# DLRM/CIN tower kernel in raw Bass: ordering of the PSUM bank `misc` between the tensor and scalar engines around the first chunk

A Trainium2 kernel in raw Bass, reviewed for correctness before it was run.

## The reference

~~~python
import numpy as np
import jax
import jax.numpy as jnp
def _softmax(x, axis=-1):
    return jax.nn.softmax(x, axis=axis)
def _gelu(x):
    return jax.nn.gelu(x, approximate=True)
def _silu(x):
    return jax.nn.silu(x)
def _sigmoid(x):
    return jax.nn.sigmoid(x)
def _layernorm(x, axis=-1, eps=1e-05):
    m = jnp.mean(x, axis=axis, keepdims=True)
    v = jnp.var(x, axis=axis, keepdims=True)
    return (x - m) / jnp.sqrt(v + eps)
def _scatter_add(tgt, idx, src, axis=0):
    return tgt.at[idx].add(src)
def _segment_sum(src, seg, n):
    return jax.ops.segment_sum(src, seg, n)
kernel_name = 'mk_dlrm_tower_d1_rec_r8_1a7abc'
def setup_inputs(seed: int=0):
    np.random.seed(seed)
    _w = jnp.asarray
    def _rec_inputs():
        import jax
        import jax.numpy as jnp
        _tk = jax.random.key(seed)
        dense_ctx = jax.random.normal(jax.random.fold_in(_tk, 190), (512, 16), jnp.float32)
        ids = jnp.stack([jax.random.randint(jax.random.fold_in(_tk, 200 + f), (512,), 0, v, jnp.int32) for f, v in enumerate([12500, 12500, 1250, 1250, 1000, 1000, 1250, 125000, 12500, 1250, 1250, 1000, 1250, 1250, 125000, 1000, 12500, 1250, 1250, 125000, 125000, 1250, 12500, 12500, 125000, 12500, 12500, 12500, 1250, 125000, 12500, 125000, 1000, 1000, 125000, 1250, 125000, 125000, 12500])], axis=1)
        tbl_0 = 0.05 * jax.random.normal(jax.random.fold_in(_tk, 500 + 0), (12500, 16), jnp.float32)
        tbl_1 = 0.05 * jax.random.normal(jax.random.fold_in(_tk, 500 + 1), (12500, 16), jnp.float32)
        tbl_2 = 0.05 * jax.random.normal(jax.random.fold_in(_tk, 500 + 2), (1250, 16), jnp.float32)
        tbl_3 = 0.05 * jax.random.normal(jax.random.fold_in(_tk, 500 + 3), (1250, 16), jnp.float32)
        tbl_4 = 0.05 * jax.random.normal(jax.random.fold_in(_tk, 500 + 4), (1000, 16), jnp.float32)
        tbl_5 = 0.05 * jax.random.normal(jax.random.fold_in(_tk, 500 + 5), (1000, 16), jnp.float32)
        tbl_6 = 0.05 * jax.random.normal(jax.random.fold_in(_tk, 500 + 6), (1250, 16), jnp.float32)
        tbl_7 = 0.05 * jax.random.normal(jax.random.fold_in(_tk, 500 + 7), (125000, 16), jnp.float32)
        tbl_8 = 0.05 * jax.random.normal(jax.random.fold_in(_tk, 500 + 8), (12500, 16), jnp.float32)
        tbl_9 = 0.05 * jax.random.normal(jax.random.fold_in(_tk, 500 + 9), (1250, 16), jnp.float32)
        tbl_10 = 0.05 * jax.random.normal(jax.random.fold_in(_tk, 500 + 10), (1250, 16), jnp.float32)
        tbl_11 = 0.05 * jax.random.normal(jax.random.fold_in(_tk, 500 + 11), (1000, 16), jnp.float32)
        tbl_12 = 0.05 * jax.random.normal(jax.random.fold_in(_tk, 500 + 12), (1250, 16), jnp.float32)
        tbl_13 = 0.05 * jax.random.normal(jax.random.fold_in(_tk, 500 + 13), (1250, 16), jnp.float32)
        tbl_14 = 0.05 * jax.random.normal(jax.random.fold_in(_tk, 500 + 14), (125000, 16), jnp.float32)
        tbl_15 = 0.05 * jax.random.normal(jax.random.fold_in(_tk, 500 + 15), (1000, 16), jnp.float32)
        tbl_16 = 0.05 * jax.random.normal(jax.random.fold_in(_tk, 500 + 16), (12500, 16), jnp.float32)
        tbl_17 = 0.05 * jax.random.normal(jax.random.fold_in(_tk, 500 + 17), (1250, 16), jnp.float32)
        tbl_18 = 0.05 * jax.random.normal(jax.random.fold_in(_tk, 500 + 18), (1250, 16), jnp.float32)
        tbl_19 = 0.05 * jax.random.normal(jax.random.fold_in(_tk, 500 + 19), (125000, 16), jnp.float32)
        tbl_20 = 0.05 * jax.random.normal(jax.random.fold_in(_tk, 500 + 20), (125000, 16), jnp.float32)
        tbl_21 = 0.05 * jax.random.normal(jax.random.fold_in(_tk, 500 + 21), (1250, 16), jnp.float32)
        tbl_22 = 0.05 * jax.random.normal(jax.random.fold_in(_tk, 500 + 22), (12500, 16), jnp.float32)
        tbl_23 = 0.05 * jax.random.normal(jax.random.fold_in(_tk, 500 + 23), (12500, 16), jnp.float32)
        tbl_24 = 0.05 * jax.random.normal(jax.random.fold_in(_tk, 500 + 24), (125000, 16), jnp.float32)
        tbl_25 = 0.05 * jax.random.normal(jax.random.fold_in(_tk, 500 + 25), (12500, 16), jnp.float32)
        tbl_26 = 0.05 * jax.random.normal(jax.random.fold_in(_tk, 500 + 26), (12500, 16), jnp.float32)
        tbl_27 = 0.05 * jax.random.normal(jax.random.fold_in(_tk, 500 + 27), (12500, 16), jnp.float32)
        tbl_28 = 0.05 * jax.random.normal(jax.random.fold_in(_tk, 500 + 28), (1250, 16), jnp.float32)
        tbl_29 = 0.05 * jax.random.normal(jax.random.fold_in(_tk, 500 + 29), (125000, 16), jnp.float32)
        tbl_30 = 0.05 * jax.random.normal(jax.random.fold_in(_tk, 500 + 30), (12500, 16), jnp.float32)
        tbl_31 = 0.05 * jax.random.normal(jax.random.fold_in(_tk, 500 + 31), (125000, 16), jnp.float32)
        tbl_32 = 0.05 * jax.random.normal(jax.random.fold_in(_tk, 500 + 32), (1000, 16), jnp.float32)
        tbl_33 = 0.05 * jax.random.normal(jax.random.fold_in(_tk, 500 + 33), (1000, 16), jnp.float32)
        tbl_34 = 0.05 * jax.random.normal(jax.random.fold_in(_tk, 500 + 34), (125000, 16), jnp.float32)
        tbl_35 = 0.05 * jax.random.normal(jax.random.fold_in(_tk, 500 + 35), (1250, 16), jnp.float32)
        tbl_36 = 0.05 * jax.random.normal(jax.random.fold_in(_tk, 500 + 36), (125000, 16), jnp.float32)
        tbl_37 = 0.05 * jax.random.normal(jax.random.fold_in(_tk, 500 + 37), (125000, 16), jnp.float32)
        tbl_38 = 0.05 * jax.random.normal(jax.random.fold_in(_tk, 500 + 38), (12500, 16), jnp.float32)
        _rk = jax.random.fold_in(_tk, 7)
        W_top1 = 0.05 * jax.random.normal(jax.random.fold_in(_tk, 801), (400, 512), jnp.float32)
        W_top2 = 0.0441942 * jax.random.normal(jax.random.fold_in(_tk, 802), (512, 256), jnp.float32)
        W_top3 = 0.0625 * jax.random.normal(jax.random.fold_in(_tk, 803), (256, 1), jnp.float32)
        b_top1 = jnp.zeros((512,), jnp.float32)
        b_top2 = jnp.zeros((256,), jnp.float32)
        return (dense_ctx, ids, tbl_0, tbl_1, tbl_2, tbl_3, tbl_4, tbl_5, tbl_6, tbl_7, tbl_8, tbl_9, tbl_10, tbl_11, tbl_12, tbl_13, tbl_14, tbl_15, tbl_16, tbl_17, tbl_18, tbl_19, tbl_20, tbl_21, tbl_22, tbl_23, tbl_24, tbl_25, tbl_26, tbl_27, tbl_28, tbl_29, tbl_30, tbl_31, tbl_32, tbl_33, tbl_34, tbl_35, tbl_36, tbl_37, tbl_38, W_top1, b_top1, W_top2, b_top2, W_top3)
    dense_ctx, ids, tbl_0, tbl_1, tbl_2, tbl_3, tbl_4, tbl_5, tbl_6, tbl_7, tbl_8, tbl_9, tbl_10, tbl_11, tbl_12, tbl_13, tbl_14, tbl_15, tbl_16, tbl_17, tbl_18, tbl_19, tbl_20, tbl_21, tbl_22, tbl_23, tbl_24, tbl_25, tbl_26, tbl_27, tbl_28, tbl_29, tbl_30, tbl_31, tbl_32, tbl_33, tbl_34, tbl_35, tbl_36, tbl_37, tbl_38, W_top1, b_top1, W_top2, b_top2, W_top3 = _rec_inputs()
    def _L0_rec_setup():
        import jax, jax.numpy as jnp
        import numpy as np
        B, F0, D = (512, 39, 16)
        CIN = [128, 128, 128]
        def _cin_layer(X0, Xi, W, b):
            H = W.shape[0]
            F0_, Fi = (X0.shape[1], Xi.shape[1])
            Wr = W.reshape(H, F0_, Fi)
            return jnp.einsum('hjk,bjd,bkd->bhd', Wr, X0, Xi) + b[None, :, None]
        key = jax.random.key(seed)
        ks = jax.random.split(key, 4)
        x = jax.random.normal(ks[0], (B, F0, D), dtype=jnp.float32)
        fields = [F0] + CIN
        inp = {'embedded_features': x}
        for i in range(len(CIN)):
            cin = F0 * fields[i]
            cout = fields[i + 1]
            kw = jax.random.fold_in(ks[1], i)
            inp[f'W{i}'] = jax.random.normal(kw, (cout, cin), dtype=jnp.float32) / np.sqrt(cin)
            inp[f'b{i}'] = jnp.zeros((cout,), dtype=jnp.float32)
        return inp
    _L0_rec_all = _L0_rec_setup()
    _L0_rec_in = {k: v for k, v in _L0_rec_all.items() if k in ('W0', 'b0', 'W1', 'b1', 'W2', 'b2')}
    del _L0_rec_all
    return {'dense_ctx': dense_ctx, 'ids': ids, 'tbl_0': tbl_0, 'tbl_1': tbl_1, 'tbl_2': tbl_2, 'tbl_3': tbl_3, 'tbl_4': tbl_4, 'tbl_5': tbl_5, 'tbl_6': tbl_6, 'tbl_7': tbl_7, 'tbl_8': tbl_8, 'tbl_9': tbl_9, 'tbl_10': tbl_10, 'tbl_11': tbl_11, 'tbl_12': tbl_12, 'tbl_13': tbl_13, 'tbl_14': tbl_14, 'tbl_15': tbl_15, 'tbl_16': tbl_16, 'tbl_17': tbl_17, 'tbl_18': tbl_18, 'tbl_19': tbl_19, 'tbl_20': tbl_20, 'tbl_21': tbl_21, 'tbl_22': tbl_22, 'tbl_23': tbl_23, 'tbl_24': tbl_24, 'tbl_25': tbl_25, 'tbl_26': tbl_26, 'tbl_27': tbl_27, 'tbl_28': tbl_28, 'tbl_29': tbl_29, 'tbl_30': tbl_30, 'tbl_31': tbl_31, 'tbl_32': tbl_32, 'tbl_33': tbl_33, 'tbl_34': tbl_34, 'tbl_35': tbl_35, 'tbl_36': tbl_36, 'tbl_37': tbl_37, 'tbl_38': tbl_38, 'W_top1': W_top1, 'b_top1': b_top1, 'W_top2': W_top2, 'b_top2': b_top2, 'W_top3': W_top3, 'L0_rec_W0': _L0_rec_in['W0'], 'L0_rec_b0': _L0_rec_in['b0'], 'L0_rec_W1': _L0_rec_in['W1'], 'L0_rec_b1': _L0_rec_in['b1'], 'L0_rec_W2': _L0_rec_in['W2'], 'L0_rec_b2': _L0_rec_in['b2']}
def reference(dense_ctx, ids, tbl_0, tbl_1, tbl_2, tbl_3, tbl_4, tbl_5, tbl_6, tbl_7, tbl_8, tbl_9, tbl_10, tbl_11, tbl_12, tbl_13, tbl_14, tbl_15, tbl_16, tbl_17, tbl_18, tbl_19, tbl_20, tbl_21, tbl_22, tbl_23, tbl_24, tbl_25, tbl_26, tbl_27, tbl_28, tbl_29, tbl_30, tbl_31, tbl_32, tbl_33, tbl_34, tbl_35, tbl_36, tbl_37, tbl_38, W_top1, b_top1, W_top2, b_top2, W_top3, L0_rec_W0, L0_rec_b0, L0_rec_W1, L0_rec_b1, L0_rec_W2, L0_rec_b2):
    import jax
    import jax.numpy as jnp
    def _L0_rec_ref(embedded_features, W0, b0, W1, b1, W2, b2):
        import jax, jax.numpy as jnp
        import numpy as np
        B, F0, D = (512, 39, 16)
        CIN = [128, 128, 128]
        def _cin_layer(X0, Xi, W, b):
            H = W.shape[0]
            F0_, Fi = (X0.shape[1], Xi.shape[1])
            Wr = W.reshape(H, F0_, Fi)
            return jnp.einsum('hjk,bjd,bkd->bhd', Wr, X0, Xi) + b[None, :, None]
        X0 = embedded_features
        Ws = [(W0, b0), (W1, b1), (W2, b2)]
        Xi = X0
        res = []
        for W, b in Ws:
            Xi = _cin_layer(X0, Xi, W, b)
            res.append(Xi.sum(axis=2))
        return jnp.concatenate(res, axis=1)
    e = jnp.stack([tbl_0[ids[:, 0]], tbl_1[ids[:, 1]], tbl_2[ids[:, 2]], tbl_3[ids[:, 3]], tbl_4[ids[:, 4]], tbl_5[ids[:, 5]], tbl_6[ids[:, 6]], tbl_7[ids[:, 7]], tbl_8[ids[:, 8]], tbl_9[ids[:, 9]], tbl_10[ids[:, 10]], tbl_11[ids[:, 11]], tbl_12[ids[:, 12]], tbl_13[ids[:, 13]], tbl_14[ids[:, 14]], tbl_15[ids[:, 15]], tbl_16[ids[:, 16]], tbl_17[ids[:, 17]], tbl_18[ids[:, 18]], tbl_19[ids[:, 19]], tbl_20[ids[:, 20]], tbl_21[ids[:, 21]], tbl_22[ids[:, 22]], tbl_23[ids[:, 23]], tbl_24[ids[:, 24]], tbl_25[ids[:, 25]], tbl_26[ids[:, 26]], tbl_27[ids[:, 27]], tbl_28[ids[:, 28]], tbl_29[ids[:, 29]], tbl_30[ids[:, 30]], tbl_31[ids[:, 31]], tbl_32[ids[:, 32]], tbl_33[ids[:, 33]], tbl_34[ids[:, 34]], tbl_35[ids[:, 35]], tbl_36[ids[:, 36]], tbl_37[ids[:, 37]], tbl_38[ids[:, 38]]], axis=1)
    z = _L0_rec_ref(e, L0_rec_W0, L0_rec_b0, L0_rec_W1, L0_rec_b1, L0_rec_W2, L0_rec_b2)
    z = z.reshape(z.shape[0], -1)
    h = jnp.concatenate([z, dense_ctx], axis=1)
    h = jnp.maximum(h @ W_top1 + b_top1, 0.0)
    h = jnp.maximum(h @ W_top2 + b_top2, 0.0)
    y = h @ W_top3
    return y
_drawn_inputs = setup_inputs
def setup_inputs(seed=0):
    import zlib
    import numpy as np
    out = dict(_drawn_inputs(seed))
    spreads = {'b_top1': (0.0, 0.1),
     'b_top2': (0.0, 0.1),
     'L0_rec_b0': (0.0, 0.1),
     'L0_rec_b1': (0.0, 0.1),
     'L0_rec_b2': (0.0, 0.1)}
    factors = {'tbl_0': 8.0,
     'tbl_1': 6.044,
     'tbl_2': 5.394,
     'tbl_3': 6.985,
     'tbl_4': 8.0,
     'tbl_5': 8.0,
     'tbl_6': 8.0,
     'tbl_7': 6.726,
     'tbl_8': 8.0,
     'tbl_9': 8.0,
     'tbl_10': 8.0,
     'tbl_11': 7.367,
     'tbl_12': 8.0,
     'tbl_13': 8.0,
     'tbl_14': 4.554,
     'tbl_15': 5.588,
     'tbl_16': 8.0,
     'tbl_17': 8.0,
     'tbl_18': 8.0,
     'tbl_19': 5.905,
     'tbl_20': 7.37,
     'tbl_21': 8.0,
     'tbl_22': 8.0,
     'tbl_23': 8.0,
     'tbl_24': 8.0,
     'tbl_25': 7.112,
     'tbl_26': 6.147,
     'tbl_27': 8.0,
     'tbl_28': 8.0,
     'tbl_29': 8.0,
     'tbl_30': 6.398,
     'tbl_31': 6.661,
     'tbl_32': 8.0,
     'tbl_33': 6.108,
     'tbl_34': 8.0,
     'tbl_35': 7.383,
     'tbl_36': 8.0,
     'tbl_37': 6.614,
     'tbl_38': 8.0,
     'L0_rec_W0': 3.207}
    for name, (base, spread) in spreads.items():
        noise = np.random.default_rng([zlib.crc32(name.encode()), seed]).standard_normal(out[name].shape)
        drawn = base * np.exp(spread * noise) if base else spread * noise
        out[name] = jnp.asarray(drawn.astype(out[name].dtype))
    for name, factor in factors.items():
        out[name] = (out[name] * factor).astype(out[name].dtype)
    return out
~~~

## The kernel before

This version failed with a data race:

~~~text
PsumBankConflict: PSUM bank conflict (core 0): PE WRITE(misc) and the earlier Activation READ(misc) both use PSUM bank 1, partitions 0-31, and nothing orders them: the earlier instruction is Activation instruction #41 and engine PE is only synchronized with Activation instructions through #40. Two engines may not access one 2048-byte PSUM bank within the same 32-partition quadrant at the same time, reads included and whether or not their bytes overlap (here partitions 0-127 on Activation and 0-127 on PE): the bank is one single-ported RAM per partition and the hardware does not arbitrate. On trn2 the NEFF runs to completion and NRT reports TRAINIUM_NC_ERROR_TYPE_PSUM_COLLISION (NRT_EXEC_COMPLETED_WITH_ERR, code 1004), a colliding read can return corrupted data and a colliding Activation or DVE write is mostly dropped; measured for every pairing of a PE write, an Activation read or write and a DVE read or write in one block, clean across quadrants and across banks. Order the two with a semaphore wait, or put them on different banks. (neuron-cc's scheduler fences such pairs, in a pass concourse does not run; Tile serializes the accesses to each PSUM bank.)
Prior Instruction I-3762 : ACT Activation wait:S[x0t_done]>=2 out=[dt.float32@x0t_set+160:[[640, 128], [40, 4], [1, 39]]] in=[dt.float32@misc_set:[[512, 128], [1, 156]], 0, 1, 0] func=ActivationFunctionType.Copy  update:S[x0t_ready]++1
[cut]
~~~

~~~python
from contextlib import ExitStack
import numpy as np
import concourse.bass as bass
from concourse import mybir
F32 = mybir.dt.float32
F32R = mybir.dt.float32r
I32 = mybir.dt.int32
U32 = mybir.dt.uint32
ALU = mybir.AluOpType
ACT = mybir.ActivationFunctionType
AX = mybir.AxisListType
P = 128
B, F, D, H = 512, 39, 16, 128
FI, FO = 4, -(-F // 4)
FP = FI * FO
F1 = F + 1
CB = P // FI
COLS = CB * D
CHUNKS = B // CB
GB = P // D
GROUPS = CB // GB
R0 = F + 1
K0 = 3 * R0
T0 = (F // 2 + 1 + 2) // 3
COPIES = -(-(2 * R0 + F + 3 * T0) // F)
TURNS = -(-(K0 + 3 * (T0 - 1)) // F)
HID1, HID2, DENSE = 512, 256, 16
XT = 4
W1_PARTS = 3
C_FI, C_B, C_MASK = 0, FI, FI + CB
C_ID = C_MASK + GB
C_ALL = C_ID + P
JB = 4
OWNERS = "ADADAADADA"
BLOCKS = len(OWNERS)
HALF = BLOCKS // 2
NA, ND = OWNERS.count("A"), OWNERS.count("D")
NA0, ND0 = OWNERS[:HALF].count("A"), OWNERS[:HALF].count("D")
YA, YD = 4, 2
assert NA * GROUPS % YA == 0 and ND * GROUPS % YD == 0 and JB * BLOCKS >= F > JB * (BLOCKS - 1)
CHAINS = 2
STEPS = JB * ND
S_HALF = JB * NA0
S_CHAIN = F - STEPS
S_SUM = S_CHAIN + CHAINS
SLOTS = S_SUM + 1
L0_TILES, L0_PRODS = 4, 2
L0_AFTER = ((0, 3), (0, 8), (1, 3), (1, 8), (2, 3), (2, 8), (3, 1))
L0_AFTER_0 = ((1, 3), (1, 6), (1, 9), (2, 2), (2, 5), (2, 8), (3, 1))
L0_REST = {3: (0,), 4: (1,), 5: (2,), 6: (3,), 7: (4,), 8: (5, 6)}
LAY_1, X0T_1 = 6, 9
LAY_AFTER, X0T_AFTER, G_AFTER = (1, 1), (2, 1), 6
DIAG_AFTER = {0: 0, 2: 1, 4: 2, 6: 3}
def lay_group(prev):
    return 0 if prev else 1
def fields_of(q):
    return range(JB * q, min(JB * q + JB, F))
def slot_of(q):
    return JB * OWNERS[:q].count("A")
def uses_before(i, ring, x):
    if i >= ring:
        return T0 * x + i - ring + 1
    return 0 if isinstance(x, int) and x == 0 else T0 * (x - 1) + range(i, T0, ring)[-1] + 1
def wait_done(engine, semaphore, count):
    if not (isinstance(count, int) and count <= 0):
        engine.wait_ge(semaphore, count)
def build(nc, a):
    ctx = ExitStack()
    with ctx:
        def sb(name, shape, dt=F32):
            return ctx.enter_context(nc.sbuf_tensor(name, shape, dt))
        def ps(name, shape=(P, 512), dt=F32):
            return ctx.enter_context(nc.psum_tensor(name, list(shape), dt))
        def sem(name):
            return ctx.enter_context(nc.semaphore(name))
        const = sb("const", [P, C_ALL])
        rows = sb("rows", [P, CHUNKS, FO], I32)
        first_row = sb("first_row", [P, FO], I32)
        emb = sb("emb", [P, 2, FO * D])
        wide = sb("wide", [P, D, FP])
        x0 = sb("x0", [FP, COLS])
        x0t = sb("x0t", [P, XT, GROUPS * F1])
        w0 = sb("w0", [K0, T0, H])
        w1h = sb("w1h", [P, F * H], F32R)
        w1l = sb("w1l", [P, F * H], F32R)
        w2 = sb("w2", [P, F, H])
        x0a = sb("x0a", [K0, COLS])
        tiles = sb("tiles", [K0, L0_TILES, COLS])
        prod0 = sb("prod0", [K0, L0_PRODS, COLS])
        x1 = sb("x1", [P, COLS])
        x1h = sb("x1h", [P, COLS], F32R)
        x1l = sb("x1l", [P, COLS], F32R)
        prods = sb("prods", [P, H, SLOTS])
        b1 = sb("b1", [P, H])
        chain = sb("chain", [P, CHAINS, H])
        x2t = sb("x2t", [P, GROUPS, H])
        diag = sb("diag", [P, 2, GB, F1])
        gram = sb("gram", [P, F1, B])
        z = sb("z", [P, 2, B])
        wt3 = sb("wt3", [P, HID2 // P])
        bias = sb("bias", [P, 2])
        bias2d = sb("bias2d", [P, 1])
        bt1 = sb("bt1", [P, HID1 // P])
        bt2 = sb("bt2", [P, HID2 // P])
        y = sb("y", [1, B])
        w0ab = gram[0:K0, 0:4, :].rearrange("p j b -> p (j b)")[:, 0:2 * T0 * H].rearrange("p (i n) -> p i n", i=2)
        x0w, x0w_a = gram[:, 8, 0:TURNS * F], gram[:, 9, 0:K0]
        assert FP == R0
        first_a = gram[0:K0, 10, 0:P]
        first_prods = gram[0:K0, 12:14, :].rearrange("p j b -> p (j b)")[:, 0:T0 * P].rearrange("p (i n) -> p i n", i=T0)
        after = prods[:, :, :].rearrange("p h s -> p (h s)")
        assert SLOTS * H >= 2 * HID1 + HID1 // P * HID2
        wt1 = after[:, 0:2 * HID1].rearrange("p (i n) -> p i n", i=2)
        wt2 = after[:, 2 * HID1:2 * HID1 + HID1 // P * HID2].rearrange("p (i n) -> p i n", i=HID1 // P)
        wt1_0, wt1d, dense = x1[:, :], x0a[0:DENSE, :], tiles[0:DENSE, 0, :]
        h1, h2 = gram[:, 0:4, :], gram[:, 4:6, :]
        scratch = nc.dram_tensor("x0_rows", (CHUNKS, COPIES * F, COLS), F32, kind="Internal").ap()
        acc0, misc = ps("acc0"), ps("misc")
        ya = [ps(f"ya{i}") for i in range(YA)]
        yd = [ps(f"yd{i}") for i in range(YD)]
        ids_in, const_in, w0_in, w2_in = (sem(n) for n in ("ids_in", "const_in", "w0_in", "w2_in"))
        w1_in = [sem(f"w1_in{i}") for i in range(W1_PARTS)]
        first_x0, first_turned, first_x0w = sem("first_x0"), sem("first_turned"), sem("first_x0w")
        first_picked, first_a_ready, first_prod = sem("first_picked"), sem("first_a_ready"), sem("first_prod")
        first_l0, first_x1, first_x1h, first_x1l = sem("first_l0"), sem("first_x1"), sem("first_x1h"), sem("first_x1l")
        bias_in, mlp0_in, mlp_in, out_done = sem("bias_in"), sem("mlp0_in"), sem("mlp_in"), sem("out_done")
        gathered = [sem(f"gathered{i}") for i in range(2)]
        tile_in = [sem(f"tile_in{i}") for i in range(L0_TILES)]
        bias2d_ready = sem("bias2d_ready")
        w0_ready = sem("w0_ready")
        w1h_ready, w1_split = sem("w1h_ready"), sem("w1_split")
        rows_ready = sem("rows_ready")
        ones_ready = sem("ones_ready")
        wide_ready = sem("wide_ready")
        lay_done, x0_ready = sem("lay_done"), sem("x0_ready")
        scratch_in = sem("scratch_in")
        x0a_in = sem("x0a_in")
        prod0_ready, l0_done = sem("prod0_ready"), sem("l0_done")
        x1_ready = sem("x1_ready")
        x1h_front, x1h_back = sem("x1h_front"), sem("x1h_back")
        x1_front, x1_back = sem("x1_front"), sem("x1_back")
        z_sums = sem("z_sums")
        ya_ready, yd_ready = sem("ya_ready"), sem("yd_ready")
        ya_used, yd_used = sem("ya_used"), sem("yd_used")
        sums_done = sem("sums_done")
        x0t_done, x0t_ready = sem("x0t_done"), sem("x0t_ready")
        diag_ready = sem("diag_ready")
        g_done, g_ready = sem("g_done"), sem("g_ready")
        tail_mm, tail_act = sem("tail_mm"), sem("tail_act")
        FIRST, REST = slice(0, P), slice(P, COLS)
        FRONT, BACK = slice(0, (GROUPS - 1) * P), slice((GROUPS - 1) * P, COLS)
        def chunk_rows(c):
            return scratch[bass.ds(c, 1), :, :].rearrange("c r n -> (c r) n")
        def turned(c):
            return x0t[:, bass.ds(c & (XT - 1), 1), :].rearrange("p c n -> p (c n)")
        w1_raw = w2[:, :, :].rearrange("p j h -> p (j h)")
        def w1_part(i):
            return slice(i * F // W1_PARTS * H, (i + 1) * F // W1_PARTS * H)
        def layer0_cols(x):
            return REST if isinstance(x, int) and x == 0 else slice(0, COLS)
        def multiply0(engine, x, i):
            if i == 0:
                engine.wait_ge(x0a_in, 3 * 16 * (x + 1))
            slot = i % L0_TILES
            engine.wait_ge(tile_in[slot], 16 * (x * len(range(slot, T0, L0_TILES)) + i // L0_TILES + 1))
            wait_done(engine, l0_done, uses_before(i, L0_PRODS, x))
            cols = layer0_cols(x)
            engine.tensor_tensor(prod0[:, i % L0_PRODS, cols], tiles[:, slot, cols], x0a[:, cols],
                                 ALU.mult).then_inc(prod0_ready, 1)
        hid, hid2 = (acc0, ya[0], ya[1], ya[2]), (yd[1], ya[3])
        block = ctx.enter_context(nc.Block())
        @block.sync
        def _(sp):
            def load_layer0(x):
                ready, free = 16 * (x + 1), T0 * x
                if not isinstance(x, int):
                    free = sp.to_reg(free)
                sp.wait_ge(scratch_in, ready)
                wait_done(sp, prod0_ready, free)
                for u in range(3):
                    sp.dma_start(x0a[u * R0:(u + 1) * R0, :], chunk_rows(x)[0:R0, :]).then_inc(x0a_in, 16)
                for i in range(T0):
                    wait_done(sp, prod0_ready, uses_before(i, L0_TILES, x))
                    sp.dma_start(tiles[:, i % L0_TILES, :],
                                 chunk_rows(x)[3 * i:3 * i + K0, :]).then_inc(tile_in[i % L0_TILES], 16)
            sp.dma_start(rows[:, :, :], a["ids"]).then_inc(ids_in, 16)
            sp.dma_start(first_row[:, :], a["first_row"]).then_inc(ids_in, 16)
            sp.dma_start(const[:, :], a["const"]).then_inc(const_in, 16)
            sp.dma_start(w0ab, a["w0ab"]).then_inc(w0_in, 16)
            for i, name in enumerate(("b0", "b2")):
                sp.dma_start(bias[:, i:i + 1], a[name].rearrange("(p o) -> p o", o=1)).then_inc(bias_in, 16)
            sp.dma_start(b1[:, :], a["b1"].rearrange("(o h) -> o h", o=1).to_broadcast([P, H])
                         ).then_inc(bias_in, 16)
            for i in range(W1_PARTS):
                sp.dma_start(w1_raw[:, w1_part(i)], a["w1"].rearrange("p j h -> p (j h)")[:, w1_part(i)]
                             ).then_inc(w1_in[i], 16)
            sp.wait_ge(x0_ready, 1)
            sp.dma_start(chunk_rows(0).rearrange("(u j) n -> j u n", u=COPIES),
                         x0[0:F, :].rearrange("p (u n) -> p u n", u=1).to_broadcast([F, COPIES, COLS]),
                         ).then_inc(scratch_in, 16)
            load_layer0(0)
            load_layer0(1)
            sp.wait_ge(w1_split, W1_PARTS)
            sp.dma_start(w2[:, :, :], a["w2"]).then_inc(w2_in, 16)
            with sp.Fori(2, CHUNKS) as x:
                load_layer0(x)
            sp.dma_start(wt3[:, :], a["w_top3"]).then_inc(mlp_in, 16)
            sp.dma_start(bt1[:, :], a["b_top1"]).then_inc(mlp_in, 16)
            sp.dma_start(bt2[:, :], a["b_top2"]).then_inc(mlp_in, 16)
            sp.wait_ge(prod0_ready, T0 * CHUNKS)
            sp.dma_start(wt1d, a["W_top1"][3 * H:, :]).then_inc(mlp0_in, 16)
            sp.dma_start(dense, a["dense_t"]).then_inc(mlp0_in, 16)
            sp.wait_ge(x1_back, CHUNKS)
            sp.wait_ge(z_sums, CHUNKS)
            sp.dma_start(wt1_0, a["W_top1"][0:H, :]).then_inc(mlp0_in, 16)
            sp.wait_ge(sums_done, 2 * GROUPS * CHUNKS)
            sp.dma_start(wt1, a["W_top1"][H:3 * H, :].rearrange("(i p) n -> p i n", p=P)).then_inc(mlp_in, 16)
            sp.dma_start(wt2, a["W_top2"].rearrange("(i p) n -> p i n", p=P)).then_inc(mlp_in, 16)
            sp.wait_ge(tail_act, 8)
            sp.dma_start(a["out"].rearrange("b o -> o b"), y[:, :]).then_inc(out_done, 16)
            sp.wait_ge(out_done, 16)
        @block.gpsimd
        def _(pool):
            def gather(c, fo_range):
                wait_done(pool, wide_ready, c - 1)
                for fo in fo_range:
                    pool.indirect_dma_start(
                        emb[:, c % 2, fo * D:(fo + 1) * D], None, a["tables"],
                        bass.IndirectOffsetOnAxis(ap=rows[:, c, fo:fo + 1].bitcast(U32), axis=0),
                    ).then_inc(gathered[c % 2], 16)
            def widen(c):
                pool.wait_ge(gathered[c % 2], 16 * FO * (c // 2 + 1))
                if c:
                    pool.wait_ge(lay_done, c)
                e = emb[:, c % 2, :].rearrange("p (f d o) -> p d f o", d=D, o=1).to_broadcast([P, D, FO, FI])
                mask = const[:, C_FI:C_FI + FI].rearrange("p (d f o) -> p d f o", d=1, f=1)
                pool.tensor_tensor(wide[:, :, :].rearrange("p d (f o) -> p d f o", o=FI), e,
                                   mask.to_broadcast([P, D, FO, FI]), ALU.mult).then_inc(wide_ready, 1)
            def block_diagonal(c, g):
                n = GROUPS * c + g
                pool.wait_ge(x0t_ready, c + 1)
                wait_done(pool, g_done, n - 1)
                row = x0t[:, c % XT, g * F1:(g + 1) * F1].rearrange("p (o j) -> p o j", o=1)
                mask = const[:, C_MASK:C_MASK + GB].rearrange("p (b o) -> p b o", o=1)
                pool.tensor_tensor(diag[:, n % 2, :, :], row.to_broadcast([P, GB, F1]),
                                   mask.to_broadcast([P, GB, F1]), ALU.mult).then_inc(diag_ready, 1)
            pool.wait_ge(ids_in, 2 * 16)
            base = first_row[:, :].rearrange("p (o f) -> p o f", o=1).to_broadcast([P, CHUNKS, FO])
            pool.tensor_tensor(rows[:, :, :], rows[:, :, :], base, ALU.add).then_inc(rows_ready, 1)
            pool.wait_ge(rows_ready, 1)
            gather(0, range(FO))
            gather(1, range(1))
            pool.memset(x0t[:, :, :].rearrange("p c (g j) -> p (c g) j", j=F1)[:, :, F:F1], 1.0).then_inc(ones_ready, 1)
            pool.wait_ge(const_in, 16)
            pool.wait_ge(ones_ready, 1)
            widen(0)
            gather(1, range(1, FO))
            gather(2, range(2))
            widen(1)
            gather(2, range(2, 6))
            multiply0(pool, 1, 0)
            gather(2, range(6, 8))
            multiply0(pool, 1, 1)
            block_diagonal(0, 0)
            gather(2, range(8, FO))
            multiply0(pool, 1, 2)
            multiply0(pool, 1, 3)
            widen(2)
            block_diagonal(0, 1)
            multiply0(pool, 1, 4)
            gather(3, range(1))
            multiply0(pool, 1, 5)
            gather(3, range(1, 2))
            multiply0(pool, 1, 6)
            block_diagonal(0, 2)
            gather(3, range(2, 6))
            block_diagonal(0, 3)
            gather(3, range(6, FO))
            for c in range(1, CHUNKS):
                if c + 2 < CHUNKS:
                    widen(c + 2)
                for i in range(T0):
                    if c + 1 < CHUNKS:
                        multiply0(pool, c + 1, i)
                    if i in DIAG_AFTER:
                        block_diagonal(c, DIAG_AFTER[i])
                    if c + 3 < CHUNKS and 2 * i < FO:
                        gather(c + 3, range(2 * i, 2 * i + 2))
        @block.tensor
        def _(pe):
            def lay_out(c):
                pe.wait_ge(wide_ready, c + 1)
                for d in range(D):
                    mm = pe.matmul(misc[0:FP, d * CB:(d + 1) * CB], wide[:, d, :], const[:, C_B:C_B + CB],
                                   start=True, stop=True)
                mm.then_inc(lay_done, 1)
            def turn_x0(c):
                for g in range(GROUPS):
                    mm = pe.transpose(misc[:, g * F:(g + 1) * F], x0[0:F, g * P:(g + 1) * P],
                                      const[0:F, C_ID:C_ID + F])
                mm.then_inc(x0t_done, 1)
            def layer0(x, i):
                pe.wait_ge(prod0_ready, T0 * x + i + 1)
                if i == 0:
                    wait_done(pe, x1_ready, x)
                cols = layer0_cols(x)
                pe.matmul(acc0[:, cols], w0[:, i, :], prod0[:, i % L0_PRODS, cols],
                          start=(i == 0), stop=(i == T0 - 1)).then_inc(l0_done, 1)
            def gram_group(n, g):
                pe.wait_ge(sums_done, 2 * n + 2)
                pe.wait_ge(diag_ready, n + 1)
                wait_done(pe, g_ready, n)
                pe.matmul(misc[:, 0:GB * F1], x2t[:, g, :],
                          diag[:, g % 2, :, :].rearrange("p b j -> p (b j)"),
                          start=True, stop=True).then_inc(g_done, 1)
            def layer1_block(n, g, q):
                k = OWNERS[:q].count(OWNERS[q])
                if OWNERS[q] == "A":
                    out, ready = ya[(NA * g + k) % YA], ya_ready
                    wait_done(pe, ya_used, NA * n + k - YA + 1)
                else:
                    out, ready = yd[(ND * g + k) % YD], yd_ready
                    wait_done(pe, yd_used, JB * (ND * n + k - YD + 1))
                fields = fields_of(q)
                cols = slice(fields[0] * H, (fields[-1] + 1) * H)
                xs, out = slice(g * P, (g + 1) * P), out[:, 0:len(fields) * H]
                pe.matmul(out, x1h[:, xs], w1h[:, cols], start=True, stop=False)
                pe.matmul(out, x1h[:, xs], w1l[:, cols], start=False, stop=False)
                pe.matmul(out, x1l[:, xs], w1h[:, cols], start=False, stop=True).then_inc(ready, 1)
            def chunk(c, prev, nxt, lay):
                l0_after, late = L0_AFTER if prev else L0_AFTER_0, lay_group(prev)
                lay_after = LAY_AFTER[0] + late, LAY_AFTER[1]
                x0t_after = X0T_AFTER[0] + late, X0T_AFTER[1]
                for g in range(0 if prev else 1, GROUPS):
                    if g == (0 if prev else 1):
                        pe.wait_ge(x1_front, c + 1)
                    if g == GROUPS - 1:
                        pe.wait_ge(x1_back, c + 1)
                    for q in range(BLOCKS):
                        if lay and (g, q) == x0t_after:
                            pe.wait_ge(x0_ready, c + 3)
                            wait_done(pe, g_ready, GROUPS * c + x0t_after[0] - 1)
                        layer1_block(GROUPS * c + g, g, q)
                        if nxt and (g, q) in l0_after:
                            layer0(c + 1, l0_after.index((g, q)))
                        if lay and (g, q) == lay_after:
                            pe.wait_ge(x0t_ready, c + 2)
                            wait_done(pe, g_ready, GROUPS * c + lay_after[0] - 1)
                            lay_out(c + 2)
                        if lay and (g, q) == x0t_after:
                            turn_x0(c + 2)
                        if q == G_AFTER:
                            if lay and g == lay_after[0]:
                                pe.wait_ge(x0_ready, c + 3)
                            if lay and g == x0t_after[0]:
                                pe.wait_ge(x0t_ready, c + 3)
                            gram_group(GROUPS * c + g - 1, (g - 1) % GROUPS)
            def first_group():
                for q in range(BLOCKS):
                    wait_done(pe, w1_split, (fields_of(q)[-1] + 1) * W1_PARTS // F + 1 if q < BLOCKS - 1 else W1_PARTS)
                    layer1_block(0, 0, q)
                    for i in L0_REST.get(q, ()):
                        if i == 0:
                            pe.wait_ge(first_x1, 1)
                        layer0(0, i)
                    if q == LAY_1:
                        pe.wait_ge(x0t_ready, 1)
                        lay_out(1)
                    if q == X0T_1:
                        pe.wait_ge(x0_ready, 2)
                        turn_x0(1)
            pe.wait_ge(const_in, 16)
            lay_out(0)
            pe.wait_ge(first_x0, 1)
            pe.transpose(yd[0][:, 0:FP], x0[:, FIRST], const[0:FP, C_ID:C_ID + FP]).then_inc(first_turned, 1)
            identity = const[:, C_ID:C_ID + P]
            pe.wait_ge(first_x0w, 1)
            pe.transpose(yd[1][0:K0, 0:P], x0w_a, identity).then_inc(first_picked, 1)
            pe.wait_ge(first_x0w, 2)
            for i in range(T0):
                pe.transpose(ya[i // 2][0:K0, i % 2 * P:(i % 2 + 1) * P], x0w[:, 3 * i:3 * i + K0],
                             identity).then_inc(first_picked, 1)
            pe.wait_ge(x0_ready, 1)
            turn_x0(0)
            pe.wait_ge(w0_ready, 1)
            for i in range(T0):
                pe.wait_ge(first_prod, i // 2 + 1)
                pe.matmul(acc0[:, FIRST], w0[:, i, :], first_prods[:, i, :],
                          start=(i == 0), stop=(i == T0 - 1)).then_inc(first_l0, 1)
            pe.wait_ge(first_x1l, 1)
            first_group()
            chunk(0, False, True, True)
            with pe.Fori(1, CHUNKS - 2) as c:
                chunk(c, True, True, True)
            chunk(CHUNKS - 2, True, True, False)
            chunk(CHUNKS - 1, True, False, False)
            def hidden1_early(m):
                cols = slice(m * P, (m + 1) * P)
                pe.matmul(hid[m][:, :], wt1_0[:, cols], z[:, 0, :], start=True, stop=False)
                pe.matmul(hid[m][:, :], wt1d[:, cols], dense, start=False, stop=False)
            pe.wait_ge(mlp0_in, 3 * 16)
            pe.wait_ge(z_sums, CHUNKS)
            hidden1_early(0)
            pe.wait_ge(ya_used, NA * GROUPS * CHUNKS - 2)
            hidden1_early(1)
            pe.wait_ge(ya_used, NA * GROUPS * CHUNKS)
            hidden1_early(2)
            hidden1_early(3)
            gram_group(GROUPS * CHUNKS - 1, GROUPS - 1)
            l2 = yd[0]
            pe.wait_ge(w2_in, 16)
            pe.wait_ge(g_ready, GROUPS * CHUNKS)
            for j in range(F):
                mm = pe.matmul(l2[:, :], w2[:, j, :], gram[:, j, :], start=(j == 0), stop=(j == F - 1))
            mm.then_inc(tail_mm, 1)
            pe.wait_ge(mlp_in, 5 * 16)
            for m, out in enumerate(hid):
                pe.matmul(out[:, :], wt1[:, 0, m * P:(m + 1) * P], gram[:, F, :], start=False, stop=False)
            pe.wait_ge(tail_act, 1)
            for m, out in enumerate(hid):
                pe.matmul(out[:, :], wt1[:, 1, m * P:(m + 1) * P], z[:, 1, :],
                          start=False, stop=True).then_inc(tail_mm, 1)
            for i in range(HID1 // P):
                pe.wait_ge(tail_act, 2 + i)
                for m, out in enumerate(hid2):
                    mm = pe.matmul(out[:, :], wt2[:, i, m * P:(m + 1) * P], h1[:, i, :],
                                   start=(i == 0), stop=(i == HID1 // P - 1))
                    if i == HID1 // P - 1:
                        mm.then_inc(tail_mm, 1)
            for i in range(HID2 // P):
                pe.wait_ge(tail_act, 6 + i)
                mm = pe.matmul(l2[0:1, :], wt3[:, i:i + 1], h2[:, i, :],
                               start=(i == 0), stop=(i == HID2 // P - 1))
            mm.then_inc(tail_mm, 1)
        @block.vector
        def _(dve):
            def multiply_add(c, g, q):
                n, k = GROUPS * c + g, OWNERS[:q].count("D")
                dve.wait_ge(yd_ready, ND * n + k + 1)
                for i, j in enumerate(fields_of(q)):
                    step = JB * k + i
                    wait_done(dve, yd_used, STEPS * n + step - CHAINS + 1)
                    product = yd[(ND * g + k) % YD][:, i * H:(i + 1) * H]
                    x = turned(c)[:, g * F1 + j:g * F1 + j + 1]
                    run = chain[:, step % CHAINS, :]
                    if step == STEPS - CHAINS:
                        wait_done(dve, sums_done, 2 * n)
                    out = run if step < STEPS - CHAINS else prods[:, :, S_CHAIN + step % CHAINS]
                    if step == 1:
                        dve.tensor_scalar(out, product, x, None, ALU.mult).then_inc(yd_used, 1)
                    else:
                        dve.scalar_tensor_tensor(out, product, x, run if step else b1[:, :],
                                                 ALU.mult, ALU.add).then_inc(yd_used, 1)
            def sum_half(c, g, half):
                n = GROUPS * c + g
                dve.wait_ge(ya_used, NA * n + (NA if half else NA0))
                if half:
                    dve.wait_ge(yd_used, STEPS * (n + 1))
                    dve.wait_ge(sums_done, 2 * n + 1)
                    wait_done(dve, g_done, n - GROUPS + 1)
                    src, out = prods[:, :, S_HALF:SLOTS], x2t[:, g, :]
                else:
                    wait_done(dve, sums_done, 2 * n)
                    src, out = prods[:, :, 0:S_HALF], prods[:, :, S_SUM]
                dve.tensor_reduce(out, src, AX.X, ALU.add).then_inc(sums_done, 1)
            def split_x1(c, cols, high, done):
                dve.wait_ge(high, c + 1)
                dve.tensor_tensor(x1l[:, cols], x1[:, cols], x1h[:, cols].bitcast(F32),
                                  ALU.subtract).then_inc(done, 1)
            def sum_dims(c):
                dve.tensor_reduce(z[:, 0, bass.ds(c * CB, CB)].rearrange("p (g b) -> p g b", g=GROUPS),
                                  x1[:, :].rearrange("p (g d b) -> p g b d", g=GROUPS, d=D), AX.X,
                                  ALU.add).then_inc(z_sums, 1)
            def first_products(i, n):
                dve.wait_ge(first_picked, i + n + 1)
                dve.tensor_tensor(first_prods[:, i:i + n, :],
                                  ya[i // 2][0:K0, 0:n * P].rearrange("p (i n) -> p i n", i=n),
                                  first_a.rearrange("p (i n) -> p i n", i=1).to_broadcast([K0, n, P]),
                                  ALU.mult).then_inc(first_prod, 1)
            def first_group():
                multiply_add(0, 0, 1)
                multiply0(dve, 0, 0)
                multiply_add(0, 0, 3)
                multiply0(dve, 0, 1)
                multiply0(dve, 0, 2)
                multiply_add(0, 0, 5)
                multiply0(dve, 0, 3)
                sum_half(0, 0, 0)
                multiply0(dve, 0, 4)
                multiply_add(0, 0, 8)
                multiply0(dve, 0, 5)
                multiply0(dve, 0, 6)
                split_x1(0, slice(P, (GROUPS - 1) * P), x1h_front, x1_front)
            def chunk(c, prev, nxt):
                for g in range(0 if prev else 1, GROUPS):
                    for half in range(2):
                        own = [q for q in range(half * HALF, (half + 1) * HALF) if OWNERS[q] == "D"]
                        for q in own:
                            multiply_add(c, g, q)
                            if q != own[0]:
                                continue
                            if nxt and (g, half) == (GROUPS - 1, 1):
                                split_x1(c + 1, FRONT, x1h_front, x1_front)
                            if (g, half) == (0 if prev else 1, 0):
                                split_x1(c, BACK, x1h_back, x1_back)
                            if half:
                                sum_half(c, g, 0)
                            elif g:
                                sum_half(c, g - 1, 1)
                            elif prev:
                                sum_half(c - 1, GROUPS - 1, 1)
                            if (g, half) == (1, 0):
                                sum_dims(c)
            dve.wait_ge(w0_in, 16)
            dve.tensor_tensor(w0[:, :, :].rearrange("p s h -> p (s h)"), w0ab[:, 0], w0ab[:, 1],
                              ALU.add).then_inc(w0_ready, 1)
            for i in range(W1_PARTS):
                dve.wait_ge(w1h_ready, i + 1)
                dve.tensor_tensor(w1l[:, w1_part(i)], w1_raw[:, w1_part(i)], w1h[:, w1_part(i)].bitcast(F32),
                                  ALU.subtract).then_inc(w1_split, 1)
            dve.wait_ge(first_a_ready, 1)
            for i in range(0, T0, 2):
                first_products(i, min(2, T0 - i))
            dve.wait_ge(first_x1h, 1)
            dve.tensor_tensor(x1l[:, FIRST], x1[:, FIRST], x1h[:, FIRST].bitcast(F32),
                              ALU.subtract).then_inc(first_x1l, 1)
            dve.wait_ge(bias_in, 3 * 16)
            first_group()
            chunk(0, False, True)
            with dve.Fori(1, CHUNKS - 1) as c:
                chunk(c, True, True)
            chunk(CHUNKS - 1, True, False)
            sum_half(CHUNKS - 1, GROUPS - 1, 1)
        @block.scalar
        def _(act):
            def evacuate_layout(c):
                act.wait_ge(lay_done, c + 1)
                wait_done(act, x0t_done, c)
                wait_done(act, scratch_in, 16 * c)
                act.activation(x0[:, :].rearrange("p (g d b) -> p g d b", g=GROUPS, d=D),
                               misc[0:FP, :].rearrange("p (d g b) -> p g d b", d=D, b=GB),
                               ACT.Copy).then_inc(x0_ready, 1)
                act.wait_ge(x0_ready, c + 1)
                act.dma_start(chunk_rows(c).rearrange("(u j) n -> j u n", u=COPIES),
                              x0[0:F, :].rearrange("p (u n) -> p u n", u=1).to_broadcast([F, COPIES, COLS]),
                              ).then_inc(scratch_in, 16)
            def evacuate_x0t(c):
                act.wait_ge(x0t_done, c + 1)
                act.activation(turned(c).rearrange("p (g j) -> p g j", j=F1)[:, :, 0:F],
                               misc[:, 0:GROUPS * F].rearrange("p (g j) -> p g j", j=F),
                               ACT.Copy).then_inc(x0t_ready, 1)
            def evacuate_x1(c):
                act.wait_ge(l0_done, T0 * (c + 1))
                wait_done(act, z_sums, c)
                cols = layer0_cols(c)
                front = slice(cols.start, FRONT.stop)
                act.activation(x1[:, cols], acc0[:, cols], ACT.Identity, bias=bias[:, 0:1]).then_inc(x1_ready, 1)
                act.wait_ge(x1_ready, c + 1)
                act.activation(x1h[:, front], x1[:, front], ACT.Copy).then_inc(x1h_front, 1)
            def split_back(c):
                wait_done(act, ya_ready, NA * GROUPS * c)
                act.activation(x1h[:, BACK], x1[:, BACK], ACT.Copy).then_inc(x1h_back, 1)
            def evacuate_gram(n):
                act.wait_ge(g_done, n + 1)
                act.activation(gram[:, :, bass.ds(n * GB, GB)],
                               misc[:, 0:GB * F1].rearrange("p (b j) -> p j b", b=GB),
                               ACT.Copy).then_inc(g_ready, 1)
            def multiply(c, g, q):
                n, k = GROUPS * c + g, OWNERS[:q].count("A")
                act.wait_ge(ya_ready, NA * n + k + 1)
                if k in (0, NA0):
                    wait_done(act, sums_done, 2 * n + (1 if k else 0) - 1)
                for i, j in enumerate(fields_of(q)):
                    mm = act.activation(prods[:, :, slot_of(q) + i], ya[(NA * g + k) % YA][:, i * H:(i + 1) * H], ACT.Copy,
                                        scale=turned(c)[:, g * F1 + j:g * F1 + j + 1])
                mm.then_inc(ya_used, 1)
            def chunk(c, prev, nxt, lay):
                if prev:
                    split_back(c)
                for g in range(0 if prev else 1, GROUPS):
                    for q in range(BLOCKS):
                        if OWNERS[q] == "A":
                            multiply(c, g, q)
                        if lay and (g, q) == (LAY_AFTER[0] + lay_group(prev), LAY_AFTER[1] + 2):
                            evacuate_layout(c + 2)
                        if lay and (g, q) == (X0T_AFTER[0] + lay_group(prev), X0T_AFTER[1] + 2):
                            evacuate_x0t(c + 2)
                        if q == G_AFTER + 1:
                            evacuate_gram(GROUPS * c + g - 1)
                        if nxt and (g, q) == (L0_AFTER[-1][0], L0_AFTER[-1][1] - 1):
                            evacuate_x1(c + 1)
            act.wait_ge(bias_in, 3 * 16)
            act.mul(bias2d[:, :], bias[:, 1:2], float(D)).then_inc(bias2d_ready, 1)
            for i in range(W1_PARTS):
                act.wait_ge(w1_in[i], 16)
                act.activation(w1h[:, w1_part(i)], w1_raw[:, w1_part(i)], ACT.Copy).then_inc(w1h_ready, 1)
            act.wait_ge(lay_done, 1)
            by_group = x0[:, :].rearrange("p (g d b) -> p g d b", g=GROUPS, d=D)
            by_dim = misc[0:FP, :].rearrange("p (d g b) -> p g d b", d=D, b=GB)
            act.activation(by_group[:, 0], by_dim[:, 0], ACT.Copy).then_inc(first_x0, 1)
            act.activation(by_group[:, 1:GROUPS], by_dim[:, 1:GROUPS], ACT.Copy).then_inc(x0_ready, 1)
            act.wait_ge(first_turned, 1)
            act.activation(x0w_a.rearrange("p (u j) -> p u j", u=3),
                           yd[0][:, 0:R0].rearrange("p (u j) -> p u j", u=1).to_broadcast([P, 3, R0]),
                           ACT.Copy).then_inc(first_x0w, 1)
            act.activation(x0w.rearrange("p (u j) -> p u j", u=TURNS),
                           yd[0][:, 0:F].rearrange("p (u j) -> p u j", u=1).to_broadcast([P, TURNS, F]),
                           ACT.Copy).then_inc(first_x0w, 1)
            act.wait_ge(first_picked, 1)
            act.activation(first_a, yd[1][0:K0, 0:P], ACT.Copy).then_inc(first_a_ready, 1)
            evacuate_x0t(0)
            act.wait_ge(first_l0, T0)
            act.activation(x1[:, FIRST], acc0[:, FIRST], ACT.Identity, bias=bias[:, 0:1]).then_inc(first_x1, 1)
            act.wait_ge(first_x1, 1)
            act.activation(x1h[:, FIRST], x1[:, FIRST], ACT.Copy).then_inc(first_x1h, 1)
            for q in range(BLOCKS):
                if OWNERS[q] == "A":
                    multiply(0, 0, q)
                if q == LAY_1 + 1:
                    evacuate_layout(1)
            evacuate_x1(0)
            split_back(0)
            evacuate_x0t(1)
            chunk(0, False, True, True)
            with act.Fori(1, CHUNKS - 2) as c:
                chunk(c, True, True, True)
            chunk(CHUNKS - 2, True, True, False)
            chunk(CHUNKS - 1, True, False, False)
            evacuate_gram(GROUPS * CHUNKS - 1)
            act.wait_ge(tail_mm, 1)
            act.wait_ge(bias2d_ready, 1)
            act.activation(z[:, 1, :], yd[0][:, :], ACT.Identity, bias=bias2d[:, 0:1]).then_inc(tail_act, 1)
            act.wait_ge(mlp_in, 5 * 16)
            for m, src in enumerate(hid):
                act.wait_ge(tail_mm, 2 + m)
                act.activation(h1[:, m, :], src[:, :], ACT.Relu, bias=bt1[:, m:m + 1]).then_inc(tail_act, 1)
            for m, src in enumerate(hid2):
                act.wait_ge(tail_mm, 6 + m)
                act.activation(h2[:, m, :], src[:, :], ACT.Relu, bias=bt2[:, m:m + 1]).then_inc(tail_act, 1)
            act.wait_ge(tail_mm, 8)
            act.activation(y[:, :], yd[0][0:1, :], ACT.Copy).then_inc(tail_act, 1)
def constants():
    pack = np.zeros((P, C_ALL), np.float32)
    for row in range(P):
        pack[row, C_FI + row // CB] = 1.0
        pack[row, C_B + row % CB] = 1.0
        pack[row, C_MASK + row % GB] = 1.0
        pack[row, C_ID + row] = 1.0
    return pack
def layer0_layout(w):
    w = w.reshape(H, F, F)
    pair = np.zeros((K0, 2, T0, H), np.float32)
    i = np.arange(F)
    for tile in range(T0):
        for u in range(3):
            shift = 3 * tile + u
            if shift > F // 2:
                continue
            pair[R0 * u:R0 * u + F, 0, tile] = w[:, i, (i + shift) % F].T
            if shift:
                pair[R0 * u:R0 * u + F, 1, tile] = w[:, (i + shift) % F, i].T
    return pair.reshape(K0, 2, T0 * H)
def kernel(**inputs):
    import concourse.bacc as bacc
    from concourse.bass_utils import run_bass_kernel_spmd
    def host(name):
        return np.ascontiguousarray(np.asarray(inputs[name]))
    tables = [host(f"tbl_{f}") for f in range(F)]
    starts = np.cumsum([0] + [len(t) for t in tables])
    field = np.minimum(np.arange(FP), F - 1).reshape(FO, FI)
    arrays = {
        "tables": np.concatenate(tables),
        "ids": host("ids").reshape(CHUNKS, CB, F)[:, :, field].transpose(3, 1, 0, 2).reshape(P, CHUNKS, FO),
        "first_row": np.repeat(starts[field.T].astype(np.int32), CB, axis=0),
        "const": constants(),
        "w0ab": layer0_layout(host("L0_rec_W0")),
        "w1": host("L0_rec_W1").reshape(H, F, H).transpose(2, 1, 0),
        "w2": host("L0_rec_W2").reshape(H, F, H).transpose(2, 1, 0),
        "b0": host("L0_rec_b0"), "b1": host("L0_rec_b1"), "b2": host("L0_rec_b2"),
        "W_top1": host("W_top1"), "W_top2": host("W_top2"),
        "dense_t": host("dense_ctx").T,
        "w_top3": host("W_top3").reshape(HID2 // P, P).T,
        "b_top1": host("b_top1").reshape(HID1 // P, P).T,
        "b_top2": host("b_top2").reshape(HID2 // P, P).T,
    }
    nc = bacc.Bacc("TRN2", target_bir_lowering=False, num_devices=1)
    aps = {}
    for name in arrays:
        arrays[name] = np.ascontiguousarray(arrays[name])
        aps[name] = nc.dram_tensor(f"in_{name}", arrays[name].shape, mybir.dt.from_np(arrays[name].dtype),
                                   kind="ExternalInput").ap()
    aps["out"] = nc.dram_tensor("out_y", (B, 1), F32, kind="ExternalOutput").ap()
    build(nc, aps)
    r = run_bass_kernel_spmd(nc, [{f"in_{n}": v for n, v in arrays.items()}], core_ids=[0])
    return r.results[0]["out_y"]
~~~

## The change

The PSUM bank `misc` is shared in turn by the layout matmuls, the transposes of x0 and the gram matmuls, each of which the scalar engine evacuates. The change makes the tensor engine wait for `x0t_ready` to reach 2, so the turned x0 of chunk 1 has left `misc` before the first gram matmul of chunk 0 overwrites it. Later chunks keep the waits they already had.

~~~diff
--- before.py
+++ after.py
@@ -349,8 +349,10 @@
                             lay_out(c + 2)
                         if lay and (g, q) == x0t_after:
                             turn_x0(c + 2)
                         if q == G_AFTER:
+                            if not prev and g == 1:
+                                pe.wait_ge(x0t_ready, 2)
                             if lay and g == lay_after[0]:
                                 pe.wait_ge(x0_ready, c + 3)
                             if lay and g == x0t_after[0]:
                                 pe.wait_ge(x0t_ready, c + 3)
~~~

## The check

The check is the build for the chip, then a run in the instruction-level simulator with its race detector on. The run must end, and the outputs must be finite and agree with the reference within bounds. The ways it can end:

A. it passes
B. a data race: two accesses to the same memory (SBUF, PSUM or DRAM) that nothing orders, a PSUM bank conflict among them
C. a semaphore race: a wait that different increments can meet, or an increment or clear that is not ordered with a wait and can change what the wait sees
D. deadlock or hang: instructions wait on each other for ever, whether the build finds the cycle, the simulator stops, or the run times out
E. NaN or inf turns up in an output or on the way
F. wrong values: finite, but they differ from the reference by more than the check allows
G. a read of memory that was never written or still holds another tile's data, or an access out of bounds
H. the build refuses the kernel: no space, an operand or instruction that the hardware rules do not allow, or a check of the builder such as low-precision accumulation
I. the chip stops the program with an error

## The review, before the run

Sizes: CHUNKS 16, GROUPS 4, T0 7, F1 40, NA 6, ND 4, STEPS 16.

**The new wait.** `turn_x0(1)` runs in the PE `first_group` at q = 9. Its reader, `evacuate_x0t(1)`, sits on ACT before `chunk(0, ...)` and raises `x0t_ready` to 2. `gram_group(0, 0)` at (g, q) = (1, 6) now waits for that 2, which closes the reported conflict.

It cannot deadlock. Before that point ACT needs nothing that PE issues behind the new wait: its `l0_done` 7 and `x0t_done` 2 both come from the PE `first_group`.

**`misc` afterwards.**
- Chunk 0: `lay_out(2)` at (2,1) waits `g_ready` 1. Gram 1 waits `x0_ready` 3. `turn_x0(2)` at (3,1) waits `g_ready` 2. Gram 2 waits `x0t_ready` 3.
- Looped chunks: gram 4c-1 waits `g_ready` 4c-1, the layout waits 4c, and the turn waits `x0_ready` c+3 and `g_ready` 4c+1.
- Every PE write follows the previous ACT read. The Trainium skill's PSUM page requires this per bank and quadrant.

**Other PSUM banks.**
- `acc0`: `layer0(x, 0)` waits `x1_ready` x; the first one waits `first_x1`.
- `ya`: block m waits `ya_used` m-3 on a ring of four. `yd`: 4(m-1) on a ring of two.
- Tail: 382 of 384 `ya_used` frees ya[0], and 384 frees the rest. `z_sums` 16 covers acc0.

**SBUF reuse.**
- `x1h` front is rewritten after `l0_done` 7(c+2), which follows groups 0 to 2. Its back waits `ya_ready` 24c.
- `x1` is guarded by `z_sums`, `x2t` by `g_done` n-3, `diag` by n-1.
- `prods` is guarded by `sums_done` 2n-1 and 2n.
- `x0t` has four slots and writes two chunks ahead; its old readers have finished.
- The scratch inside `gram` is dead once `first_l0` reaches 7.

**Progress.** Pool issues `block_diagonal(0, 0)` before `multiply0(pool, 1, 2)`, so gram 0 has its operand. `multiply0(1, 2..6)` need `l0_done` 8 to 12, which PE supplies from (1,3) to (2,5). `evacuate_x1(1)` after ACT (3,0) needs PE (3,1), whose own waits are met earlier. The tail counts come to 8 and 8, and `mlp_in` to 80.

**Fields of the first group: least trust.** `OWNERS = "ADADAADADA"` has D at indices 1, 3, 6 and 8. The DVE `chunk` derives [1, 3] and [6, 8] from the string. The hand-written DVE `first_group` instead calls `multiply_add(0, 0, 1)`, `(0, 0, 3)`, `(0, 0, 5)` and `(0, 0, 8)`. Block 5 belongs to A.

Inside `multiply_add(0, 0, 5)`, `k = OWNERS[:q].count("D")` is 2, the same k that block 6 would give. It therefore waits `yd_ready` 3, reads yd[0] and performs steps 8 to 11. Every semaphore count and bank stays right, so neither a hang nor a race reveals it.

`for i, j in enumerate(fields_of(q))` runs over fields 20 to 23. PE filled that bank from `fields_of(6)`, fields 24 to 27. The four products are thus scaled by `turned(c)[..., j]` of the wrong fields. ACT handles the real block 5 correctly, so fields 24 to 27 never meet their own x0.

The damage is x2 for chunk 0, group 0: batch rows 0 to 7, all 16 dims and all 128 maps. Four of 39 terms are wrong, an error near sqrt(8/39) = 0.45 of x2's spread. It feeds both the x2 sums and the gram behind the third layer.

Estimated spreads of the summed features are 1.8, 0.7 and 0.3, with 1 for the 16 dense columns. That gives 10 to 20 percent error in y on those eight rows, far above the rounding left by the high/low f32r split. Only a bound that averages loosely over 512 rows would let it through. The earlier run stopped at the race, so its outputs were never compared.

**Numerics elsewhere.** The shift layout of layer 0 (40u mod 39 = u), the zero weights beyond shift 19, bias2 times D and the W_top1 row slices all match the reference. No unwritten read was found.

A 6%, B 8%, C 1%, D 3%, E 1%, F 78%, G 1%, H 1%, I 1%
Forecast: F

## The result

The version gave wrong values.

~~~text
output 0 (512, 1): relative error 2.905e-02 (under 2e-2 is asked for); farthest at (1, 0): -0.12615764141082764 for 0.07308194041252136
~~~

## The repair

A later version passed the same check. Against the failing version:

~~~diff
--- before.py
+++ after.py
@@ -485,8 +485,8 @@
                 multiply_add(0, 0, 3)
                 multiply0(dve, 0, 1)
                 multiply0(dve, 0, 2)
-                multiply_add(0, 0, 5)
                 multiply0(dve, 0, 3)
+                multiply_add(0, 0, 6)
                 sum_half(0, 0, 0)
                 multiply0(dve, 0, 4)
                 multiply_add(0, 0, 8)
~~~

## Why

**The fault.** `OWNERS = "ADADAADADA"` gives the vector engine blocks 1, 3, 6 and 8. The tensor engine and the scalar engine take their blocks from that string. So does `chunk` on the vector engine, through `if OWNERS[q] == "D"`. The vector engine's `first_group` lists its blocks by hand, and one entry disagrees: `multiply_add(0, 0, 5)`. Block 5 belongs to A.

**How the call behaves.** In `multiply_add`, `k = OWNERS[:q].count("D")` is 2 for q = 5, and also 2 for q = 6.
- It waits for `yd_ready` to reach 3, the increment the tensor engine raises after block 6.
- It reads `yd[(ND * g + k) % YD]`, which is yd[0], where block 6 was written.
- It performs steps 8 to 11, raises `yd_used` four times, and uses the same two chains as block 6 would.

Every bank, step and semaphore value is therefore that of block 6. Only the field numbers differ. `fields_of(5)` is 20 to 23, while the products in yd[0] were made from `fields_of(6)`, 24 to 27. The scalar operand is `turned(c)[:, g * F1 + j:g * F1 + j + 1]` with the wrong j. The products of fields 24 to 27 are scaled by x0 of fields 20 to 23. The scalar engine handles the real block 5 correctly, so no product is lost, but four of 39 are wrongly scaled.

**From there to the message.** The wrong sums are x2 of chunk 0, group 0: batch rows 0 to 7, since GB is 8. They enter `gram`, and so both the x2 features and the third layer's features. The farthest element is (1, 0), within those rows. If only eight of 512 rows are off, those rows are of average size and the measure is a ratio of norms, 2.905e-02 overall means about 0.23 on those rows. The formula of the measure is not shown.

**What the change under review did.** `pe.wait_ge(x0t_ready, 2)` orders the first gram matmul after `evacuate_x0t(1)`. The race reported before no longer comes first, and the run now gets as far as comparing outputs. The wrong call stands outside the diff and was already in the earlier version, whose failure was the race.

**The repair.** Replacing `multiply_add(0, 0, 5)` by `multiply_add(0, 0, 6)` pairs fields 24 to 27 with their own x0. That is a cure: it corrects the index and leaves every count as it was.

The repair also places the call after `multiply0(dve, 0, 3)`. Apart from the `tile_in` of its own tile, that product waits only for `l0_done` to reach 2, which follows block 4, so it can run before block 6 is ready. The old place would not deadlock either: block 6 needs `yd_used` at 4 and the layer-0 products 0 to 2, and the vector engine supplies all of these earlier. By the code the move is scheduling. No run of the new index at the old place is shown.

**Not settled.** No list of errors per row is shown, so it is an inference from the code that rows 8 to 511 were right.

## On a chip

It would do the same harm on a chip: the instruction stream itself names the wrong scalar column, so the first eight rows come out finite and wrong, with no error raised. This rests on the code; no chip run is shown.

## The review in hindsight

The review was right, and for the right reason. The deciding step was to compare each hand-written call in the vector engine's `first_group` with the positions of D in `OWNERS`, and then to work out what `multiply_add` does with q = 5. Seeing that k is the same for 5 and 6 explained why no wait, bank or count would give the error away. It also placed the damage in rows 0 to 7, where the farthest element (1, 0) lies.

Its closing of the `misc` race held too: the result names values and no race.

One step was left open. The review put the error at "10 to 20 percent error in y on those eight rows" and remarked that a bound averaging over 512 rows might let it through, but did not work that case out. With a ratio of norms, eight rows of 512 weigh sqrt(8/512) = 0.125, which gives 1.3 to 2.5 percent, on both sides of the 2e-2 asked for. The measured 2.905e-02 is above that range, so the damage to those rows was probably somewhat underestimated.

## What to carry to other kernels

When a schedule string drives several engines and one engine repeats it by hand in a prologue, compare every hand-written index with the string. An index that feeds both a count of earlier entries and a list of fields can be wrong in the second while every semaphore and bank stays right, so neither a race detector nor a hang will show it. When a change removes a race that stopped the run, the outputs may never have been compared before, so code outside the diff needs reading too.
